# A change to a kernel

A Trainium2 kernel in raw Bass. Each change is traced through the code before it is run; then its result is given, and at the end why.

## The inputs

From the reference program:

~~~python
kernel_name = 'mk_adaln_ffn_d2_seqx_r4_87d449'
~~~

The reference program's inputs, by name, type and shape:

~~~text
x: float32 [64, 64, 1024]
cond_128: float32 [64, 128]
fside_S_0: float32 [64]
L0_cond_weight: float32 [64, 16, 9]
L0_cond_c_weight: float32 [64, 128]
L0_ffn_weight: float32 [1024, 1024]
L1_cond_W0: float32 [128, 128]
L1_cond_b0: float32 [128]
L1_cond_W1: float32 [128, 128]
L1_cond_b1: float32 [128]
L1_cond_W2: float32 [128, 8]
L1_cond_b2: float32 [8]
L1_cond_weight: float32 [8, 64, 64, 1]
L1_cond_bias_k: float32 [8, 64]
L1_ffn_W: float32 [1024, 1024]
L1_ffn_b: float32 [1024]
L1_ffn_A: float32 [1024, 32]
L1_ffn_Bmat: float32 [32, 1024]
L1_ffn_LiMEs: float32 [8, 32]
~~~

## The kernel

This version passes the check below. Parts that the changes do not touch are left out, as marked.

~~~python
from contextlib import ExitStack
import numpy as np
import concourse.bass as bass
from concourse import mybir
F32 = mybir.dt.float32
F16 = mybir.dt.float16
BF16 = mybir.dt.bfloat16
U32 = mybir.dt.uint32
I32 = mybir.dt.int32
ALU = mybir.AluOpType
ACT = mybir.ActivationFunctionType
AX = mybir.AxisListType
P = 128
B, CH, L = 64, 64, 1024
# ... lines 15 to 17 left out
MB = L // PH
MW = MB + 1
NT = B // 2
NL = L // P
HALF = L // 2
NK, HID = 8, 128
R, E = 32, 8
ZR = R + E
NTOK = B * CH
NANCH = NTOK // 2
NJ = NANCH // P
ZW = 64 + ZR
QMAX = 127.0
HALF_BIAS = 1536.0
MAGIC = 12582912.0 + 0x6600
EXPMASK = 0x7F800000
TOP = 13
X_TOP = 14
RING = 6
ORD = 4
KEPT = NT - ORD
SAVED = NT - RING
# ... lines 40 to 45 stand in the diff
SPLIT = 3 + LEAD
PHW = GRP * 2 * MW
BATCHES = ((0, 28), (28, 30), (30, NT))
PACK = {}
PACK_W = 0
for _name, _n in (("condT", B), ("w_ctx", GRP * P), ("fside", GRP), ("mw0", HID), ("mw1", HID), ("mw2", NK), ("mb01", 2), ("mb2", NK),
                  ("w8", NL * E), ("a", NL * R), ("limes", R), ("mixb", CH), ("limes4", 4 * R)):
    PACK[_name] = slice(PACK_W, PACK_W + _n)
    PACK_W += _n
PACK_1 = PACK["w8"].start
def program(nc, x, x_phases, conv_taps, pack, w_nat, w_rows, w_q, mix_w, mix_rows, w_b, b_ffn, out):
    ctx = ExitStack()
    with ctx:
        ctx.enter_context(nc.allow_non_contiguous_dma(reason="small weights"))
        def sb(name, shape, dt):
            return ctx.enter_context(nc.sbuf_tensor(name, shape, dt))
        sems = {}
        def sem(name):
            if name not in sems:
                sems[name] = ctx.enter_context(nc.semaphore(name))
            return sems[name]
# ... lines 67 to 69 left out
        ffn_wT = sb("ffn_wT", [P, 2, NL, L], F16)
        wq_nat = ffn_wT[:, :, :, :].rearrange("p a c l -> p (a c l)").bitcast(F32)
        ring = sb("ring", [P, RING, L], F32)
# ... lines 73 to 76 left out
        wqT = sb("wqT", [P, PH, L], BF16)
        wqT_flat = wqT[:, :, :].rearrange("p a l -> p (a l)").bitcast(F16)
        z_parts = wqT_flat[0:3 * R + 5, 0:NTOK]
        mix_home = sb("mix_home", [P, 4 * L], F32)
# ... lines 81 to 83 left out
        x_in = sb("x_in", [P, 3, L], F32)
# ... lines 85 to 87 left out
        x_part = split_flat[:, 0:2 * L].rearrange("p (a n) -> p a n", a=2)
        yb = sb("yb", [P, 2, 8, MB], F32)
        yv = sb("yv", [P, 8, MB], F32)
        yq_both = sb("yq_both", [P, 2, L], BF16)
        yq = yv[:, :, :].bitcast(F16).rearrange("p s (m w) -> p s m w", w=2)[:, :, :, 0]
        yqT = yq_both[:, :, :].rearrange("p a (s m) -> p a s m", s=PH)
        f_all = sb("f_all", [P, 2 * L + 8], F16)
        f_both = f_all[:, 0:2 * L].rearrange("p (a l) -> p a l", a=2)
        f16 = f_both[:, 0, :]
        abs_junk = f_all[:, L:2 * L].bitcast(BF16)
        phase_junk = f_all[:, L:2 * L + 8].bitcast(BF16)
        x1 = sb("x1", [P, 2, L], F32)
        wst = sb("wst", [P, 2, L], F32)
        wsc_b = sb("wsc_b", [P, L], F32)
        bias_b = sb("bias_b", [P, E], F32)
        x_more = sb("x_more", [P, 2, L], F32)
        row_bias = sb("row_bias", [P, L], F32)
# ... lines 105 to 170 left out
        unscale = sb("unscale", [P, NT], F32)
# ... lines 172 to 174 left out
        b_parts = sb("b_parts", [3 * R + 5, L], F16)
# ... lines 176 to 183 left out
        pair_top = sb("pair_top", [P, PAIRS], F32)
# ... lines 185 to 191 left out
        ps = ctx.enter_context(nc.psum_tensor("ps", [P, 8 * 512], F32))
        def bank(n, k=1):
            return ps[:, n * 512:(n + k) * 512]
        ps_conv, ps_mix, ps_tr, ps_small, ps_dense = bank(0, 2), bank(2, 2), bank(4), bank(5), bank(6, 2)
        ps_trh = ps_tr.bitcast(F16)
        ps_g = bank(2, 4)
        ends_dram = nc.dram_tensor("ends_scratch", [3, NT, P], F16, kind="Internal").ap()
        rows_dram = nc.dram_tensor("rows_scratch", [4, L], F16, kind="Internal").ap()
        aggb_dram = nc.dram_tensor("aggb_scratch", [B * CH], F32, kind="Internal").ap()
        x1_dram = nc.dram_tensor("x1_scratch", [NT, P, L], F32, kind="Internal").ap()
        x2_dram = nc.dram_tensor("x2_scratch", [SAVED, P, L], F32, kind="Internal").ap()
        def acc_bank(t, h):
            if t == 0:
                return bank(2 + h)
            return bank(6) if h == 0 and t < NT - 2 else bank(h)
        def agg_bank(j):
            return bank(3 + j % 2)
        def rank_bank(t):
            return bank(7) if t < NT - 4 else ps_tr
        def dense_bank(n, h):
            return bank(6 + h) if n % 2 == 0 else bank(h)
        def delta_bank(n, h):
            return bank(2 + 2 * (n % 2) + h)
        def pair_banks(j):
            return bank(6 + j % 2), bank(0), bank(7 - j % 2)
# ... lines 217 to 231 left out
        def xb(n):
            s = n % NXB
            if s == 0:
                return x_ph[:, 2, 0:L]
            if s < 4:
                return x_in[:, s - 1, :]
            return x1[:, s - 4, :] if s < 6 else wst[:, s - 6, :]
        def t_stage(q, r):
            return x_more[:, r, :] if q % 3 == 0 else stage_b[r] if q == 1 else wst[:, r, :]
        t_homes = (x_ph[:, :, :].rearrange("p s n -> p (s n)")[:, 0:2 * L].bitcast(F16), wqT_flat[:, NTOK:2 * NTOK],
                   mix_flat[:, 0:4 * L], mix_flat[:, 4 * L:8 * L])
# ... lines 243 to 248 left out
        def x_tile(j, i):
            return ring[:, x2_slot(ORD + 2 * j + i), :]
# ... lines 251 to 260 left out
        def _(sp):
            def load_wq(o):
                sp.dma_start(wq_nat[:, o * L:(o + 1) * L], w_q[o * P:(o + 1) * P, :]).then_inc(sem(f"wq_loaded{o}"), 16)
# ... lines 264 to 336 left out
            def fetch_x1(n):
                t = ORDER[n]
# ... lines 339 to 346 left out
                elif n < NXB:
                    sp.wait_ge(sem("t_lo_ready"), 6)
                else:
                    sp.wait_ge(sem(f"xb_moved{n % NXB}"), 32 * (n // NXB))
                sp.wait_ge(sem(f"x1_saved{t % 2}"), 16 * (t // 2 + 1))
                sp.dma_start(xb(n), x1_dram[t]).then_inc(sem(f"xb_moved{n % NXB}"), 16)
            def fetch_x2(n):
                t = ORDER[n]
                if n < RING + ORD:
                    sp.wait_ge(sem("dense_ready"), 2 * (n - RING) + 2)
                else:
                    sp.wait_ge(sem("s_lo_ready"), 2 * ((n - RING - ORD) // 2 + 1))
# ... lines 359 to 416 left out
        def _(pe):
            mm, tr = nc.tensor.matmul, nc.tensor.transpose
            def wq_transposed(o):
# ... lines 420 to 423 left out
                q = wq_nat[:, o * L:(o + 1) * L].bitcast(F16).rearrange("p (m e w) -> p e m w", e=PH, w=2)
                for e in range(PH):
                    last = tr(bank(6 + o % 2).bitcast(F16)[:, e * P:(e + 1) * P], q[:, e, :, 0], identh[:, :])
                last.then_inc(sem("wqT_psum"), 1)
            def wq_scales_out(h):
# ... lines 429 to 433 left out
                for o in range(4 * h, 4 * h + 4):
                    last = mm(ps_mix[:, o * P:(o + 1) * P], wq_scale[:, o:o + 1].to_broadcast([P, P]), ident[:, :], start=True, stop=True)
                last.then_inc(sem("wsc_psum"), 1)
            def agg_weights(j):
# ... lines 438 to 441 left out
                for n in range(4 * j, 4 * j + 4):
                    o = n % 2 * 8 * NT
                    last = mm(agg_bank(n // 2)[:, o:o + 8 * NT], kw[:, n * P:(n + 1) * P], att_sets.rearrange("p t s -> p (t s)"), start=True, stop=True)
                last.then_inc(sem("agg_psum"), 1)
            def split_conv(t):
# ... lines 447 to 451 left out
                lo, hi = slice(0, P // 2), slice(P // 2, P)
                here, there = slice(0, MB), slice(1, MW)
                parts = ((0, 0), (1, 0), (0, 1))
                def part(i, g, o, k, w, view, first=False, last=False):
                    a, n = parts[i]
                    return mm(ps_conv[o, g * 2 * MB:(g + 1) * 2 * MB], conv_h[k, n, g, w.start + o.start:w.start + o.stop], xp[k, a, g, :, view],
                              start=first and i == 0, stop=last and i == 2, skip_group_check=True)
                for g in range(GRP):
                    if g == 2:
                        wait(pe, "f_ready", 2 * t - 4)
                    for i in range(3):
                        part(i, g, lo, slice(0, P), slice(P, 2 * P), here, first=g % 2 == 0)
                        part(i, g, hi, slice(0, P), slice(0, P), there, first=g % 2 == 0)
                for g in range(2):
                    for i in range(3):
                        part(i, g, lo, hi, slice(0, P), there, last=g == 1)
                        part(i, g + 2, lo, lo, slice(0, P), there, last=g == 1)
                        part(i, g, hi, lo, slice(P, 2 * P), here, last=g == 1)
                        last = part(i, g + 2, hi, hi, slice(P, 2 * P), here, last=g == 1)
                last.then_inc(sem("conv_ready"), 1)
            def conv(t):
# ... lines 473 to 475 left out
                lo, hi = slice(0, P // 2), slice(P // 2, P)
                here, there = slice(0, MB), slice(1, MW)
                def part(g, o, k, w, view, first=False, last=False):
                    return mm(ps_conv[o, g * 2 * MB:(g + 1) * 2 * MB], conv_w[k, g, w.start + o.start:w.start + o.stop], xp[k, g, :, view],
                              start=first, stop=last, skip_group_check=True)
                for g in range(GRP):
                    if g == 2 and t > 3:
                        wait(pe, "f_ready", 2 * t - 4)
                    part(g, lo, slice(0, P), slice(P, 2 * P), here, first=g % 2 == 0)
                    part(g, hi, slice(0, P), slice(0, P), there, first=g % 2 == 0)
                for g in range(2):
                    part(g, lo, hi, slice(0, P), there, last=g == 1)
                    part(g + 2, lo, lo, slice(0, P), there, last=g == 1)
                    part(g, hi, lo, slice(P, 2 * P), here, last=g == 1)
                    last = part(g + 2, hi, hi, slice(P, 2 * P), here, last=g == 1)
# ... lines 491 to 493 left out
            def x_total(t):
# ... lines 495 to 498 left out
                mm(ps_small[:, 140:141], ones_b[:, :], top, start=True, stop=True).then_inc(sem("x_total_psum"), 1)
            def batch_total(n):
# ... lines 501 to 504 left out
                mm(ps_small[:, 142:142 + hi - lo], ones_b[:, :], tops, start=True, stop=True).then_inc(sem("total_psum"), 1)
# ... lines 506 to 514 left out
            def mix(t):
# ... lines 516 to 522 left out
                for k in range(NL):
                    for j in range(2):
                        for e in range(2):
                            b, l = slice(e * CH, (e + 1) * CH), k * P + j * 64
                            last = mm(bank(2 + e)[j * 64:(j + 1) * 64, k * CH:(k + 1) * CH], x1[b, t % 2, l:l + 64], mixT[b, t, :],
                                      start=True, stop=True)
                last.then_inc(sem("mix_ready"), 2)
            def int_product(t, h, lo=0, hi=PH):
# ... lines 531 to 540 left out
                for p in range(lo, hi):
                    last = mm(acc_bank(t, h), yqT[:, t % 2, p, :], wqT[:, p, h * HALF:(h + 1) * HALF], start=p == 0, stop=p == PH - 1)
# ... lines 543 to 552 left out
            def z_bias_sums():
                pe.wait_ge(sem("z_w_ready"), 1)
                for n, c in ((0, 0), (1, 64)):
                    for k in range(NL):
                        last = mm(bank(7)[64:ZW, 0:1], z_w[:, k, c:c + ZR], ones16[:, 0:1],
                                  start=n == 0 and k == 0, stop=n == 1 and k == NL - 1)
                last.then_inc(sem("z_col_psum"), 1)
            def rank_pair(t):
# ... lines 561 to 572 left out
                if t < KEPT:
                    for k in range(NL):
                        o = 64 * (k % 2)
                        last = mm(rank[o:o + ZR, 0:2 * P], z_f[:, k, :], x2_sums[:, s:s + 2, k, :],
                                  start=k < 2, stop=k >= NL - 2, skip_group_check=True)
                    last.then_inc(sem("z_psum"), 1)
                    return
                for k in range(NL):
                    mm(rank[0:ZW, 0:2 * P], z_w[:, k, :], x2_cols[:, s:s + 2, 0, k, :], start=k == 0, stop=False, skip_group_check=True)
                for k in range(NL):
                    o = 64 * (k % 2)
                    last = mm(rank[o:o + ZR, 0:2 * P], z_w[:, k, 0:ZR], x2_cols[:, s:s + 2, 1, k, :],
                              start=False, stop=k >= NL - 2, skip_group_check=True)
                last.then_inc(sem("z_psum"), 1)
            anchors = zT.rearrange("p (j a e) -> p j a e", a=P, e=2)
            def logits_out(j):
# ... lines 589 to 593 left out
                return mm(ps_small[:, o:o + 2 * E], anchors[0:ZR, j, :, 1], gate_w[:, :], start=True, stop=True)
            def dense(n, h, lo=0, hi=NL):
# ... lines 596 to 607 left out
                for k in range(lo, hi):
                    for i, (a, w) in enumerate(((0, 0), (0, 1), (1, 0))):
                        last = mm(o, x2_cols[:, x2_slot(n), a, k, :], ffn_wT[:, w, k, h * HALF:(h + 1) * HALF],
# ... lines 611 to 613 left out
            def warm(n):
                for _ in range(n):
                    mm(bank(3), ones_b[:, :], ones_b[:, :].unsqueeze(1).to_broadcast([P, 4, P]), start=True, stop=True)
# ... lines 617 to 619 left out
            for g in range(GRP):
                last = mm(ps_small[:, 128 + g * B:128 + (g + 1) * B], pk[:, PACK["w_ctx"]][:, g * P:(g + 1) * P],
                          pk[:, PACK["condT"]], start=True, stop=True)
            last.then_inc(sem("ctx_psum"), 1)
            mm(bank(2)[:, 0:B], pk[:, PACK["mw0"]], pk[:, PACK["condT"]], start=True, stop=True).then_inc(sem("mlp_psum"), 1)
            warm(2)
            pe.wait_ge(sem("h_act"), 1)
            mm(bank(2)[:, 64:64 + B], pk[:, PACK["mw1"]], h0[:, :], start=True, stop=True).then_inc(sem("mlp_psum"), 1)
            warm(2)
            pe.wait_ge(sem("h_act"), 2)
            mm(bank(2)[0:B, 128:128 + NK], h1[:, :], pk[:, PACK["mw2"]], start=True, stop=True).then_inc(sem("mlp_psum"), 1)
# ... lines 631 to 633 left out
            mm(bank(3)[:, 0:NT], att_rep[:, :, :, :].rearrange("b s k e -> b (s k e)"), pair_of[:, :], start=True, stop=True).then_inc(sem("mlp_psum"), 1)
            tr(bank(2)[0:NK, 192:192 + B], att_n[:, :], ident[0:B, 0:B]).then_inc(sem("mlp_psum"), 1)
# ... lines 636 to 643 left out
            mm(bank(2)[0:B, 256:256 + CH], attT[:, :], pk[0:NK, PACK["mixb"]], start=True, stop=True).then_inc(sem("mlp_psum"), 1)
            tr(bank(2)[0:R, 384:384 + E], pk[0:E, PACK["limes"]], ident[0:E, 0:E]).then_inc(sem("mlp_psum"), 1)
# ... lines 646 to 670 left out
            mm(ps_small[:, 300:309], s_top[:, 0:1].to_broadcast([9, P]), ident[0:9, 0:9], start=True, stop=True).then_inc(sem("s_top_psum"), 1)
# ... lines 672 to 678 left out
            for c in range(3, NT):
# ... lines 680 to 698 left out
                if c == W_BOUND + 1:
                    pe.wait_ge(sem("w_max_ready"), 2)
                    mm(ps_small[:, 300:301], w_top[:, 0:1].to_broadcast([1, P]), ident[0:1, 0:1], start=True, stop=True).then_inc(sem("w_top_psum"), 1)
# ... lines 702 to 750 left out
            mm(ps_small[:, 128:130], g_top[:, 0:1].to_broadcast([2, P]), ident[0:2, 0:2], start=True, stop=True).then_inc(sem("g_top_psum"), 1)
# ... lines 752 to 759 left out
            for i in range(4):
                for k in range(4):
                    q = slice(k * 32, (k + 1) * 32)
                    last = mm(bank(2 + k)[0:R, i * P:(i + 1) * P], limes_n[q, i, :], gateT[q, :], start=True, stop=True)
# ... lines 764 to 767 left out
            def z_top_out():
                pe.wait_ge(sem("z_top_ready"), 1)
                for i in range(2):
                    last = mm(ps_small[:, 128 + i * NT:128 + (i + 1) * NT], z_col4[:, i:i + 1].to_broadcast([NT, P]), ident[0:NT, 0:NT], start=True, stop=True)
                last.then_inc(sem("z_top_psum"), 1)
            def delta(n):
                t = ORDER[n]
                pe.wait_ge(sem("z_parts_ready"), (t // 8 + 1) % 4 + 1)
                if n == 0:
                    pe.wait_ge(sem("b_parts_ready"), 2)
                    pe.wait_ge(sem("b_rows_loaded"), 80)
                    pe.wait_ge(sem("z_rows_loaded"), 80)
                wait(pe, "delta_added", 2 * (n - 1))
                for h in range(2):
                    last = mm(delta_bank(n, h), z_parts[:, t * P:(t + 1) * P], b_parts[:, h * HALF:(h + 1) * HALF], start=True, stop=True)
                last.then_inc(sem("delta_ready"), 1)
            def x2_part(j, i, half):
                return lambda a, k: x_home(j, i)[:, a, (4 * half + k) * P:(4 * half + k + 1) * P]
            def s_part(j, i, s):
                return lambda a, k: s_home(j, i)[:, s, a, k * P:(k + 1) * P]
            def w_part_of(row, col):
# ... lines 789 to 798 stand in the diff
                pe.wait_ge(sem("x_lo_ready"), 2 * j + 2)
                wait(pe, "pair_folded", 7 * (j - 1) + 6 if j else 0)
                if j == 0:
                    pe.wait_ge(sem("folded"), 2 * ORD - 3)
                product(sum_a, x2_part(j, 0, 0), w_part_of(0, 0), True)
                for n in deltas[0]:
                    delta(n)
                pe.wait_ge(sem("s_lo_ready"), 2 * j + 2)
                wait(pe, "pair_folded", 7 * (j - 1) + 4 if j else 0)
                if j == 0:
                    pe.wait_ge(sem("t_lo_ready"), 8)
                    pe.wait_ge(sem("folded"), 2 * ORD - 1)
                product(sum_b, s_part(j, 1, 1), t_part(0, 0), True)
                for n in deltas[1]:
                    delta(n)
                pe.wait_ge(sem("pair_folded"), 7 * j + 1)
                product(sum_a, s_part(j, 0, 0), t_part(1, 1), False)
                for n in deltas[2]:
                    delta(n)
                pe.wait_ge(sem("pair_folded"), 7 * j + 2)
                product(sum_b, s_part(j, 0, 1), w_part_of(1, 1), False)
                for n in deltas[3]:
                    delta(n)
                pe.wait_ge(sem("pair_folded"), 7 * j + 3)
                product(sum_a, s_part(j, 1, 0), t_part(0, 1), False)
                for n in deltas[4]:
                    delta(n)
                if j == 0:
                    z_max_out()
                wait(pe, "pair_folded", 7 * j)
                product(sum_c, x2_part(j, 0, 1), w_part_of(1, 0), True)
                for n in deltas[5]:
                    delta(n)
# ... lines 832 to 846 stand in the diff
            def wq_out(o):
                act.wait_ge(sem("wqT_psum"), o + 1)
                A(wqT[:, :, o * P:(o + 1) * P], bank(6 + o % 2).bitcast(F16).rearrange("p (e c) -> p e c", e=PH),
                  ACT.Copy, bias=-HALF_BIAS).then_inc(sem("wqT_ready"), 1)
            def agg_out(j):
                act.wait_ge(sem("agg_psum"), j // 2 + 1)
                A(mixT[:, :, 16 * j:16 * j + 16].rearrange("p t (n s) -> p t n s", n=2), agg_bank(j).rearrange("p (n t s) -> p t n s", n=2, s=8), ACT.Copy).then_inc(sem("agg_ready"), 1)
            def row_sums(t):
                wait(act, "x1_ready", 2 * t + 2)
                wait(act, "xsum_ready", splits(t + 3 + LEAD))
                A(abs_junk, x1[:, t % 2, :], ACT.Abs, accum_out=t_sum[:, t:t + 1]).then_inc(sem("x1sum_ready"), 1)
            def phase_sums(t):
                act.wait_ge(sem(f"ph_loaded{ph_sem(t)}"), 16 * ph_count(t))
                wait(act, "x1sum_ready", min(t - LEAD - 3, SPLIT))
                wait(act, "xsum_ready", splits(t - 1))
                wait(act, "w_sum_ready", len([s for s in sum_steps if s < t - LEAD]))
# ... lines 863 to 873 left out
            def high(t, h):
# ... lines 875 to 881 left out
                if t < KEPT:
                    A(x2_sums[:, t % RING, :, h * CH:(h + 1) * CH], bank(2 + h).rearrange("p (c t) -> p c t", c=NL),
                      ACT.Copy).then_inc(sem("hi_ready"), 1)
                    return
                A(x2_cols[:, t % RING, 0, :, h * CH:(h + 1) * CH], bank(2 + h).rearrange("p (c t) -> p c t", c=NL),
# ... lines 887 to 917 left out
            def normalized(n):
                t, s = ORDER[n], x2_slot(n)
# ... lines 920 to 925 left out
            def x_high(j):
# ... lines 927 to 933 left out
                if j >= 3:
                    act.wait_ge(sem("prod_ready"), 7 * (j - 2))
                for i, lo in ((1, HALF), (0, 0)):
                    A(x_home(j, i)[:, 0, lo:L], x_tile(j, i)[:, lo:L], ACT.Copy).then_inc(sem("x_hi_ready"), 1)
            def s_high(j):
                wait(act, "prod_ready", 7 * (j - 2) + 5 if j >= 2 else 0)
# ... lines 940 to 948 left out
            def z_bias(k):
# ... lines 950 to 952 left out
                cols = zT[64:ZW, k * 1024:(k + 1) * 1024]
                A(cols, cols, ACT.Copy, scale=z_col[64:ZW, :]).then_inc(sem("z_bias_ready"), 1)
            mb01 = pk[:, PACK["mb01"]]
            act.wait_ge(sem("mlp_psum"), 1)
            A(h0[:, :], bank(2)[:, 0:B], ACT.Gelu, bias=mb01[:, 0:1]).then_inc(sem("h_act"), 1)
            act.wait_ge(sem("mlp_psum"), 2)
            A(h1[:, :], bank(2)[:, 64:64 + B], ACT.Gelu, bias=mb01[:, 1:2]).then_inc(sem("h_act"), 1)
# ... lines 960 to 964 left out
            A(attT[:, :], bank(2)[0:NK, 192:192 + B], ACT.Copy).then_inc(sem("attT_ready"), 1)
# ... lines 966 to 973 left out
            A(gate_w[0:R, E:2 * E], bank(2)[0:R, 384:384 + E], ACT.Copy).then_inc(sem("limesT_ready"), 1)
# ... lines 975 to 977 left out
            A(agg_b[:, :], bank(2)[0:B, 256:256 + CH], ACT.Copy).then_inc(sem("agg_b_ready"), 1)
# ... lines 979 to 982 left out
            A(wsc_b[:, 0:HALF], bank(2), ACT.Copy).then_inc(sem("wsc_ready"), 1)
# ... lines 984 to 988 left out
            for c in range(3, NT):
# ... lines 990 to 1005 left out
                if c == 5:
                    act.wait_ge(sem("z_col_psum"), 1)
                    A(z_col[64:ZW, :], bank(7)[64:ZW, 0:1], ACT.Copy).then_inc(sem("z_col_ready"), 1)
# ... lines 1009 to 1056 left out
            A(gateT, bank(2)[:, 0:P], ACT.Copy).then_inc(sem("gateT_ready"), 1)
            def z_high(i, k):
                act.wait_ge(sem("z_scaled"), i + 1)
                for n in range(2):
                    A(z_parts[n * R:(n + 1) * R, k * 1024:(k + 1) * 1024], zT[0:R, k * 1024:(k + 1) * 1024], ACT.Copy).then_inc(sem("z_high"), 1)
            def store(n, cols=slice(0, L), parts=7):
                if n < ORD:
                    act.wait_ge(sem("folded"), 2 * n + 2)
                else:
                    act.wait_ge(sem("pair_folded"), 7 * ((n - ORD) // 2) + parts)
                act.wait_ge(sem("delta_added"), 2 * n + 2)
                act.dma_start(out_t[ORDER[n]][:, cols], xb(n)[:, cols]).then_inc(sem(f"xb_moved{n % NXB}"), 16)
            x_high(1)
            s_high(1)
            z_high(0, 3)
            normalized(8)
            normalized(9)
            x_high(2)
# ... lines 1075 to 1081 stand in the diff
                    z_high(j // 2 + 1, j // 2)
                if j + 2 < PAIRS:
                    normalized(ORD + 2 * j + 4)
                    normalized(ORD + 2 * j + 5)
                    x_high(j + 2)
                for n in range(stored + due // 2, stored + due):
                    store(n)
# ... lines 1089 to 1099 stand in the diff
            g.memset(ones_b[:, :], 1.0).then_inc(sem("ones_ready"), 1)
            g.memset(ident[:, :], 0.0).then_inc(sem("ident_zero"), 1)
            g.memset(identb[:, :], 0.0).then_inc(sem("ident_zero"), 1)
            g.memset(identh[:, :], 0.0).then_inc(sem("ident_zero"), 1)
            pool.wait_ge(sem("ident_zero"), 3)
            for m in (ident, identb, identh):
                g.affine_select(out=m[:, :], in_=m[:, :], compare_op=ALU.not_equal, fill=1.0, base=0,
                                pattern=[[-1, P]], channel_multiplier=1).then_inc(sem("ident_ready"), 1)
            g.memset(ones16[:, :], 1.0)
            g.memset(z_w[:, :, :], 0.0).then_inc(sem("zeros_ready"), 1)
            def wq_round(o):
                pool.wait_ge(sem("wq_scaled"), 2 * o + 2)
                s = wq_nat[:, o * L:(o + 1) * L]
                g.tensor_scalar(s, s, wq_inv[:, o:o + 1], MAGIC, ALU.mult, ALU.add).then_inc(sem("wq_rounded"), 1)
            for o in range(NL):
                wq_round(o)
            def add_layer0(t, h):
# ... lines 1117 to 1122 left out
                s = slice(h * HALF, (h + 1) * HALF)
                g.tensor_tensor(x1[:, t % 2, s], x_in[:, t % 3, s], f16[:, s], ALU.add).then_inc(sem("x1_ready"), 1)
# ... lines 1125 to 1130 left out
            def t_sums(q, ops=(0, 1, 2, 3)):
                pool.wait_ge(sem("t_scaled"), 2 * q + 2)
                r0, r1 = t_stage(q, 0), t_stage(q, 1)
                lo, hi = slice(0, HALF), slice(HALF, L)
# ... lines 1135 to 1144 left out
            def x_low(j):
                for i, lo in ((1, HALF), (0, 0)):
                    pool.wait_ge(sem("x_hi_ready"), 2 * j + (1 if i else 2))
                    h = x_home(j, i)
                    g.tensor_tensor(h[:, 1, lo:L], x_tile(j, i)[:, lo:L], h[:, 0, lo:L], ALU.subtract).then_inc(sem("x_lo_ready"), 1)
            def s_sums(j):
                pool.wait_ge(sem("x_lo_ready"), 2 * j + 2)
                a, b = x_tile(j, 0), x_tile(j, 1)
                lo, hi = slice(0, HALF), slice(HALF, L)
                for i, (o, x, y, op) in enumerate(((b[:, hi], b[:, lo], b[:, hi], ALU.add), (b[:, lo], a[:, lo], b[:, lo], ALU.subtract),
# ... lines 1155 to 1187 left out
            for j in range(1, PAIRS):
# ... lines 1189 to 1192 left out
        def _(dve):
# ... lines 1194 to 1205 left out
            link(v.tensor_reduce(pair_of[:, :], of_pairs, AX.X, ALU.add))
            link(v.tensor_reduce(half_of[:, :], of_pairs.rearrange("b t e -> b e t"), AX.X, ALU.add))
            link(v.tensor_reduce(set_mask[:, :].rearrange("p (g b) -> p b g", b=2), ident[:, :].rearrange("p (b g c) -> p b g c", b=2, c=CG), AX.X, ALU.add))
            def wq_maxima(o):
                dve.wait_ge(sem(f"wq_loaded{o}"), 16)
                v.tensor_reduce(wq_max[:, o:o + 1], wq_nat[:, o * L:(o + 1) * L], AX.X, ALU.max, apply_absolute_value=True).then_inc(sem("wq_max_ready"), 1)
# ... lines 1212 to 1217 left out
            def channel_bias():
                dve.wait_ge(sem("ctx_psum"), 1)
                link(v.tensor_tensor(ybias[:, :, :, :], ps_small[:, 128:128 + GRP * B].rearrange("p (g t b) -> p t g b", g=GRP, b=2),
                                     pk[:, PACK["fside"]].unsqueeze(1).unsqueeze(3).to_broadcast([P, NT, GRP, 2]), ALU.add))
            def attention_logits():
                dve.wait_ge(sem("mlp_psum"), 3)
                v.tensor_tensor(att[:, :], bank(2)[0:B, 128:128 + NK], pk[0:B, PACK["mb2"]], ALU.add).then_inc(sem("att_logits_ready"), 1)
                dve.wait_ge(sem("att_logits_ready"), 1)
                v.tensor_reduce(att_s[:, 0:1], att[:, :], AX.X, ALU.max, negate=True).then_inc(sem("att_logits_ready"), 1)
            def attention():
                dve.wait_ge(sem("att_exp_ready"), 1)
                link(v.tensor_reduce(att_s[:, 1:2], att_e[:, :], AX.X, ALU.add))
# ... lines 1230 to 1233 left out
            def attention_sets():
                dve.wait_ge(sem("mlp_psum"), 4)
                v.tensor_tensor(att_sets, bank(3)[:, 0:NT].unsqueeze(2).to_broadcast([P, NT, 8]),
                                set_mask[:, :].unsqueeze(1).to_broadcast([P, NT, 8]), ALU.mult).then_inc(sem("att_logits_ready"), 1)
            def small_maxima():
# ... lines 1239 to 1243 left out
                for n, src in zip((0, 1, 2, 3, 4, 5, 7, 8), (pk[:, PACK["w8"]], pk[:, PACK["a"]], pk[0:E, PACK["limes"]], b_flat[:, :], bias_flat[:, :],
                                                             agg_b[:, :], kw_flat[:, :], wq_max[:, :])):
                    v.tensor_reduce(s_max[0:{2: E, 5: B}.get(n, P), n:n + 1], src, AX.X, ALU.max, apply_absolute_value=True).then_inc(sem("s_max_ready"), 1)
            def small_scales():
                dve.wait_ge(sem("s_top_psum"), 2)
                link(v.tensor_scalar(scal[:, 0:1], ps_small[:, 307:308], 1.0, None, ALU.mult))
                link(v.tensor_scalar(f_scal[:, 0:1], ps_small[:, 308:309], 1.01 * L * QMAX, None, ALU.mult))
                link(v.tensor_scalar(s_exp[:, :], ps_small[:, 300:307], 1e-20, None, ALU.max))
                link(v.tensor_scalar(s_exp[:, :].bitcast(U32), s_exp[:, :].bitcast(U32), EXPMASK, None, ALU.bitwise_and))
                v.tensor_scalar(s_up[:, :].bitcast(I32), s_exp[:, :].bitcast(I32), -1.0, float((254 + TOP) << 23), ALU.mult, ALU.add).then_inc(sem("s_scale_ready"), 1)
                v.tensor_scalar(s_down[:, :].bitcast(I32), s_exp[:, :].bitcast(I32), float(-(TOP << 23)), None, ALU.add).then_inc(sem("s_scale_ready"), 1)
# ... lines 1255 to 1265 left out
            def conv_bias(t):
# ... lines 1267 to 1271 left out
                if t < SPLIT:
                    v.tensor_tensor(yb[:, t % 2, :, :], sets, bias, ALU.add).then_inc(sem("yb_ready"), 1)
                else:
                    v.scalar_tensor_tensor(yb[:, t % 2, :, :], sets, x_down[:, t:t + 1], bias, ALU.mult, ALU.add).then_inc(sem("yb_ready"), 1)
# ... lines 1276 to 1289 left out
            def scales(t):
                wait(dve, "max_psum", t + 1)
                v.tensor_scalar(yscale[:, :], ps_small[:, 128:136], 1.0 / QMAX, 1e-30, ALU.mult, ALU.max).then_inc(sem("scale_ready"), 1)
                v.tensor_tensor_reduce(tok_junk[:, :], ps_small[:, 128:136], (set_mask if t < SPLIT else set_mask_s)[:, :], scale=1.0 / QMAX, scalar=0.0,
                                       op0=ALU.mult, op1=ALU.add, accum_out=tok_scale[:, t:t + 1]).then_inc(sem("scale_ready"), 1)
# ... lines 1295 to 1297 left out
            def layer0(t, h):
# ... lines 1299 to 1303 left out
                s = slice(h * HALF, (h + 1) * HALF)
# ... lines 1305 to 1308 left out
            def phase_scale(t):
                dve.wait_ge(sem("x_scale_ready"), 3 * splits(t) - 2)
                link(v.tensor_scalar(x_bound[:, 1:2].bitcast(U32), x_bound[:, 0:1].bitcast(U32), EXPMASK, None, ALU.bitwise_and))
                v.tensor_scalar(x_up[:, t:t + 1].bitcast(I32), x_bound[:, 1:2].bitcast(I32), -1.0, float((254 + X_TOP) << 23), ALU.mult, ALU.add).then_inc(sem("x_scale_ready"), 1)
                v.tensor_scalar(x_down[:, t:t + 1].bitcast(I32), x_bound[:, 1:2].bitcast(I32), float(-(X_TOP << 23)), None, ALU.add).then_inc(sem("x_scale_ready"), 1)
# ... lines 1314 to 1316 left out
            def batch_sums(n):
# ... lines 1318 to 1323 left out
                v.scalar_tensor_tensor(t_sum[:, lo:hi], tok_scale[:, lo:hi], f_scal[:, 0:1], x_sum[:, lo:hi], ALU.mult, ALU.add).then_inc(sem("tile_sum_ready"), 1)
# ... lines 1325 to 1328 left out
            def batch_scale(n):
# ... lines 1330 to 1332 left out
                v.tensor_scalar(t_up[:, lo:hi].bitcast(I32), bound[:, 1, lo:hi].bitcast(I32), -1.0, float((254 + TOP) << 23), ALU.mult, ALU.add).then_inc(sem("t_ready"), 1)
                v.tensor_scalar(t_down[:, lo:hi].bitcast(I32), bound[:, 1, lo:hi].bitcast(I32), float(-(TOP << 23)), None, ALU.add).then_inc(sem("t_ready"), 1)
            def w_abs(k):
                dve.wait_ge(sem(f"w_loaded{k % 2}"), 16 * (k // 2 + 1))
                v.tensor_reduce(w_part[:, k:k + 1], wst[:, k % 2, :], AX.X, ALU.add, apply_absolute_value=True).then_inc(sem("w_abs_ready"), 1)
# ... lines 1338 to 1341 left out
            def low(t, h):
# ... lines 1343 to 1346 left out
                cols = slice(h * CH, (h + 1) * CH)
                v.scalar_tensor_tensor(x2_cols[:, t % RING, 1, :, cols], bank(2 + h).rearrange("p (k t) -> p k t", k=NL),
                                       t_up[:, t:t + 1], x2_cols[:, t % RING, 0, :, cols],
                                       ALU.mult, ALU.subtract).then_inc(sem("lo_ready"), 1)
            def rank_out(t):
                if t < KEPT:
                    dve.wait_ge(sem("z_psum"), t // 2 + 1)
                    dve.wait_ge(sem("z_bias_ready"), t // 8 + 1)
                    cols = slice(t * P, (t + 2) * P)
                    link(v.tensor_tensor(z_lo[:, :], rank_bank(t)[64:ZW, 0:2 * P], zT[64:ZW, cols], ALU.add))
                    v.tensor_tensor(zT[0:ZR, cols], rank_bank(t)[0:ZR, 0:2 * P], z_lo[:, :], ALU.add).then_inc(sem("z_ready"), 2)
                    return
                for i in range(2):
# ... lines 1360 to 1363 left out
                    cols = slice((t + i) * P, (t + i + 1) * P)
                    link(v.scalar_tensor_tensor(z_lo[:, 0:P], rank_bank(t)[64:ZW, i * P:(i + 1) * P], t_down[64:ZW, t + i:t + i + 1], zT[64:ZW, cols],
                                           ALU.mult, ALU.add))
                    v.scalar_tensor_tensor(zT[0:ZR, cols], rank_bank(t)[0:ZR, i * P:(i + 1) * P], t_down[0:ZR, t + i:t + i + 1],
                                           z_lo[:, 0:P], ALU.mult, ALU.add).then_inc(sem("z_ready"), 1)
# ... lines 1369 to 1371 left out
            def pair_scales():
                each = t_down[:, 0:KEPT].rearrange("p (j e) -> p j e", e=2)
                link(v.tensor_tensor(pair_top[:, :], each[:, :, 0], each[:, :, 1], ALU.max))
                link(v.tensor_scalar(pair_down[:, :].rearrange("p (j e) -> p j e", e=2), pair_top[:, :].unsqueeze(2).to_broadcast([P, PAIRS, 2]),
                                     2.0, None, ALU.mult))
                link(v.tensor_scalar(unscale[:, 0:KEPT], pair_down[:, :], w_down[:, 0:1], None, ALU.mult))
                v.tensor_scalar(pair_inv[:, :].bitcast(I32), pair_down[:, :].bitcast(I32), -1.0, float(254 << 23), ALU.mult, ALU.add).then_inc(sem("pair_inv_ready"), 1)
# ... lines 1379 to 1384 left out
            def fold(n, h):
                dve.wait_ge(sem("dense_ready"), 2 * n + h + 1)
                dve.wait_ge(sem(f"xb_moved{n}"), 16)
                t = ORDER[n]
                buf = xb(n)[:, h * HALF:(h + 1) * HALF]
                v.scalar_tensor_tensor(buf, dense_bank(n, h), unscale[:, t:t + 1], buf, ALU.mult, ALU.add).then_inc(sem("folded"), 1)
# ... lines 1391 to 1425 left out
            v.tensor_copy(wsc_b[:, HALF:L], bank(3)).then_inc(sem("wsc_ready"), 1)
            layer0(0, 1)
            small_scales()
            for c in range(3, NT):
# ... lines 1430 to 1452 left out
                if c == W_BOUND + 1:
# ... lines 1454 to 1456 left out
                    v.tensor_scalar(w_up[:, :].bitcast(I32), w_exp[:, :].bitcast(I32), -1.0, float((253 + TOP) << 23), ALU.mult, ALU.add).then_inc(sem("w_scale_ready"), 1)
                    v.tensor_scalar(w_down[:, :].bitcast(I32), w_exp[:, :].bitcast(I32), float(-((TOP - 1) << 23)), None, ALU.add).then_inc(sem("w_scale_ready"), 1)
# ... lines 1459 to 1508 left out
            link(v.tensor_scalar(unscale[:, KEPT:NT], t_down[:, KEPT:NT], w_down[:, 0:1], None, ALU.mult))
# ... lines 1510 to 1519 left out
            link(v.tensor_tensor(h_log, h_log, bias_b[:, 0:E].unsqueeze(1).to_broadcast([P, NJ, E]), ALU.add))
# ... lines 1521 to 1531 left out
            link(v.tensor_tensor(lg, h_log, d_log, ALU.add))
# ... lines 1533 to 1535 left out
            link(v.tensor_reduce(gsm[:, 1, :], ex, AX.X, ALU.add))
# ... lines 1537 to 1543 left out
            link(v.tensor_scalar(flat(mk), flat(mk), 1.0, None, ALU.add))
            link(v.reciprocal(flat(mk), flat(mk)))
            link(v.tensor_tensor(wt, pr, mk, ALU.mult))
            link(v.tensor_reduce(gsm[:, 3, :], wt, AX.X, ALU.add))
            link(v.tensor_scalar(gsm[:, 4, :], gsm[:, 3, :], 1e-9, None, ALU.add))
# ... lines 1549 to 1557 left out
                dve.wait_ge(sem("z_mixed"), i + 1)
                v.tensor_reduce(z_max[:, 8 * k:8 * k + 8], zT[0:R, k * 1024:(k + 1) * 1024].rearrange("p (t c) -> p t c", c=P),
                                AX.X, ALU.max, apply_absolute_value=True).then_inc(sem("z_max_ready"), 1)
            def ends():
                dve.wait_ge(sem("agg_b_loaded"), 32)
                v.tensor_scalar(row_ends[:, 0, :], mixb_row[:, :], z_col4[:, 3:4], None, ALU.mult).then_inc(sem("row_ends_ready"), 1)
                v.tensor_scalar(row_ends[:, 2, :], z_col4[:, 2:3].to_broadcast([NT, P]), s_down[0:NT, 4:5], None, ALU.mult).then_inc(sem("row_ends_ready"), 1)
                dve.wait_ge(sem("row_ends_ready"), 2)
                v.scalar_tensor_tensor(row_ends[:, 1, :], mixb_row[:, :], z_col4[:, 3:4], row_ends[:, 0, :], ALU.mult, ALU.subtract).then_inc(sem("row_ends_ready"), 1)
            def z_scale(k):
                zk = zT[0:R, k * 1024:(k + 1) * 1024].rearrange("p (t c) -> p t c", c=P)
                v.tensor_tensor(zk, zk, z_up[0:R, 8 * k:8 * k + 8].unsqueeze(2).to_broadcast([R, 8, P]), ALU.mult).then_inc(sem("z_scaled"), 1)
            def z_low(i, k):
                dve.wait_ge(sem("z_high"), 2 * i + 2)
                s = slice(k * 1024, (k + 1) * 1024)
                v.tensor_tensor(z_parts[2 * R:3 * R, s], zT[0:R, s], z_parts[0:R, s], ALU.subtract).then_inc(sem("z_parts_ready"), 1)
            def add_delta(n, folds):
# ... lines 1575 to 1580 stand in the diff
                    buf = xb(n)[:, h * HALF:(h + 1) * HALF]
                    v.scalar_tensor_tensor(buf, delta_bank(n, h), unscale_d[:, t:t + 1], buf, ALU.mult, ALU.add).then_inc(sem("delta_added"), 1)
            def pair_fold(j, i, after=0, deltas=0):
                a, b, c = pair_banks(j)
                n1, n2 = ORD + 2 * j, ORD + 2 * j + 1
                src, n, h = ((a, n1, 0), (b, n2, 1), (a, n1, 1), (b, n1, 1), (a, n2, 1), (c, n1, 0), (a, n2, 0))[i]
                dve.wait_ge(sem("prod_ready"), 7 * j + i + 1)
                dve.wait_ge(sem(f"xb_moved{n % NXB}"), 32 * (n // NXB) + 16)
                if after:
                    dve.wait_ge(sem("pair_folded"), 7 * j + after)
                wait(dve, "delta_added", deltas)
                t = ORDER[n]
                buf = xb(n)[:, h * HALF:(h + 1) * HALF]
                v.scalar_tensor_tensor(buf, src, unscale[:, t:t + 1], buf, ALU.mult, ALU.add).then_inc(sem("pair_folded"), 1)
            fold(3, 0)
            z_product(3)
            z_maxima(0, 3)
            z_product(0)
            pair_fold(0, 0)
            z_maxima(1, 0)
            z_product(1)
            pair_fold(0, 1)
            z_maxima(2, 1)
            z_product(2)
            pair_fold(0, 2)
            z_maxima(3, 2)
            pair_fold(0, 3, after=3)
            fold(3, 1)
            pair_fold(0, 4, after=2)
# ... lines 1610 to 1614 left out
            link(v.tensor_scalar(z_col4[:, 2:3].bitcast(I32), z_col4[:, 0:1].bitcast(I32), -1.0, float(254 << 23), ALU.mult, ALU.add))
            v.tensor_scalar(z_col4[:, 1:2], z_col4[:, 2:3], z_unit[0:NT, 0:1], None, ALU.mult).then_inc(sem("z_top_ready"), 1)
            link(v.tensor_scalar(z_col4[:, 3:4], z_col4[:, 2:3], w_down[0:NT, 0:1], None, ALU.mult))
            pair_fold(0, 5, after=1)
            dve.wait_ge(sem("z_top_psum"), 2)
            link(v.tensor_scalar(z_both[:, :, :].rearrange("p a t -> p (a t)"), ps_small[:, 128:128 + 2 * NT], 1.0, None, ALU.mult))
            z_scale(3)
            ends()
            pair_fold(0, 6)
            z_low(0, 3)
            pair_fold(1, 0)
            pair_fold(1, 1)
            pair_fold(1, 2)
            add_delta(0, 7)
            pair_fold(1, 3, after=3)
            add_delta(1, 7)
            pair_fold(1, 4, after=2)
            add_delta(2, 7)
            z_scale(0)
            pair_fold(1, 5, after=1)
# ... lines 1635 to 1650 stand in the diff
                pair_fold(j, 5, after=1)
                if j in (2, 4):
# ... lines 1653 to 1669 stand in the diff
    from concourse import mybir as _mybir
    from concourse.bass_utils import run_bass_kernel_spmd as _run
    f = {name: _np.ascontiguousarray(a) for name, a in inputs.items()}
    xs = f["x"].reshape(NT, 2, GRP, CG, MB, PH).transpose(0, 5, 3, 2, 1, 4)
    phases = _np.zeros((NT, PH, CG, GRP, 2, MW), _np.float32)
    phases[:, 0:4, :, 0:2, :, 0:MB] = xs[:, 0:4, :, 0:2]
    phases[:, 4:8, :, 0:2, :, 1:MW] = xs[:, 4:8, :, 0:2]
    phases[:, 4:8, :, 2:4, :, 0:MB] = xs[:, 0:4, :, 2:4]
    phases[:, 0:4, :, 2:4, :, 1:MW] = xs[:, 4:8, :, 2:4]
    wc = f["L0_cond_weight"].reshape(GRP, CG, CG, TAPS)[:, :, :, ::-1].transpose(2, 0, 3, 1)
    taps = _np.zeros((PH, CG, GRP, 16, CG), _np.float32)
    for p in range(PH):
        v = (p + 4) % PH
        taps[p, :, 0:2, v:v + TAPS] = wc[:, 0:2]
        taps[v, :, 2:4, v:v + TAPS] = wc[:, 2:4]
    mix_rows = _np.zeros((2, GRP, NK, 2, NL, 2, CH), _np.float32)
# ... lines 1686 to 1712 left out
    args.append(nc.dram_tensor("out", (B, CH, L), F32, kind="ExternalOutput").ap())
# ... lines 1714 to 1716 left out
~~~

## The check

Each version is built for the chip and then run in the instruction-level simulator with its race detector on. The run must end, and the outputs must be finite and agree with the reference within bounds. A version can fail by a data race, a semaphore race, a deadlock, NaN or inf, wrong values, a read of memory that it has not written, or a refusal by the build. The simulator fills memory that was never written with NaN and refuses most reads of bytes that still belong to an earlier tile.

## Change 1, to the kernel above

~~~diff
--- before.py
+++ after.py
@@ -40,6 +40,7 @@
 ORDER = tuple(range(KEPT, NT)) + tuple(range(SAVED, KEPT)) + tuple(range(SAVED))
 NXB = 8
 PAIRS = KEPT // 2
+THREES = 8
 W_ABS, W_BOUND, W_SUMS, W_SPLIT, W_TURN = 3, 12, 13, 14, 27
 T_SCALE, T_SUMS = 29, 30
 LEAD = 3
@@ -789,10 +790,10 @@
                 return lambda w, k: ffn_wT[:, w, 4 * row + k, col * HALF:(col + 1) * HALF]
             def t_part(r, col):
                 return lambda w, k: t_home(k)[:, w, r, col * HALF:(col + 1) * HALF]
-            def product(b, left, right, fresh):
+            def product(b, left, right, fresh, cols=slice(0, HALF)):
                 for k in range(4):
                     for i, (a, w) in enumerate(((0, 0), (0, 1), (1, 0))):
-                        last = mm(b, left(a, k), right(w, k), start=fresh and k == 0 and i == 0, stop=k == 3 and i == 2, skip_group_check=True)
+                        last = mm(b[:, cols], left(a, k), right(w, k)[:, cols], start=fresh and k == 0 and i == 0, stop=k == 3 and i == 2, skip_group_check=True)
                 last.then_inc(sem("prod_ready"), 1)
             def pair(j, deltas):
                 sum_a, sum_b, sum_c = pair_banks(j)
@@ -832,15 +833,19 @@
                 if j == 0:
                     z_top_out()
                 pe.wait_ge(sem("pair_folded"), 7 * j + 5)
-                product(sum_a, x2_part(j, 1, 1), t_part(1, 0), False)
+                if j < PAIRS - 1:
+                    product(sum_a, x2_part(j, 1, 1), t_part(1, 0), False)
+                else:
+                    product(sum_a, x2_part(j, 1, 1), t_part(1, 0), False, slice(0, HALF // 2))
+                    product(sum_a, x2_part(j, 1, 1), t_part(1, 0), False, slice(HALF // 2, HALF))
             pair(0, ((), (), (), (), (), ()))
             pair(1, ((), (), (0,), (1,), (2,), (3,)))
-            for j in range(2, PAIRS - 3):
+            for j in range(2, THREES):
                 pair(j, ((2 * j,), (2 * j + 1,), (), (), (), ()))
-            for j in range(PAIRS - 3, PAIRS - 1):
-                n = 2 * (PAIRS - 3) + 3 * (j - PAIRS + 3)
+            for j in range(THREES, PAIRS - 1):
+                n = 2 * THREES + 3 * (j - THREES)
                 pair(j, ((n,), (n + 1,), (n + 2,), (), (), ()))
-            pair(PAIRS - 1, ((), (NT - 4,), (), (NT - 3,), (NT - 2,), (NT - 1,)))
+            pair(PAIRS - 1, ((NT - 1,), (), (), (), (), ()))
         @block.scalar
         def _(act):
             A = nc.scalar.activation
@@ -1075,7 +1080,7 @@
             s_high(2)
             stored = 0
             for j in range(1, PAIRS):
-                due = (4, 2, 2, 2, 2, 2, 2, 2, 2, 2, 3, 3, 2)[j - 1]
+                due = (4, 2, 2, 2, 2, 2, 2, 2, 2, 3, 3, 2, 2)[j - 1]
                 for n in range(stored, stored + due // 2):
                     store(n)
                 if j in (1, 3, 5):
@@ -1089,11 +1094,13 @@
                 stored += due
                 if j + 2 < PAIRS:
                     s_high(j + 2)
+            store(NT - 2, slice(HALF, L), 4)
             store(NT - 1, slice(HALF, L), 5)
-            store(NT - 2, parts=6)
-            store(NT - 1, slice(0, HALF))
+            store(NT - 2, slice(0, HALF), 6)
+            store(NT - 1, slice(0, HALF // 2), 7)
+            store(NT - 1, slice(HALF // 2, HALF), 8)
             for s in range(NXB):
-                act.wait_ge(sem(f"xb_moved{s}"), 32 * len(range(s, NT, NXB)) + (16 if s == (NT - 1) % NXB else 0))
+                act.wait_ge(sem(f"xb_moved{s}"), 32 * len(range(s, NT, NXB)) + {(NT - 2) % NXB: 16, (NT - 1) % NXB: 32}.get(s, 0))
         @block.gpsimd
         def _(pool):
             g = nc.gpsimd
@@ -1575,6 +1582,8 @@
                 dve.wait_ge(sem("delta_ready"), n + 1)
                 if n < ORD:
                     dve.wait_ge(sem("folded"), 2 * n + 2)
+                else:
+                    dve.wait_ge(sem(f"xb_moved{n % NXB}"), 32 * (n // NXB) + 16)
                 wait(dve, "pair_folded", folds)
                 t = ORDER[n]
                 for h in range(2):
@@ -1635,16 +1644,17 @@
             add_delta(3, 7)
             pair_fold(1, 6)
             for j in range(2, PAIRS - 1):
-                late = j >= PAIRS - 3
-                n = 2 * min(j, PAIRS - 3) + 3 * max(j - PAIRS + 3, 0)
+                late = j >= THREES
+                n = 2 * min(j, THREES) + 3 * max(j - THREES, 0)
+                own = n + 2 >= ORD + 2 * j
                 pair_fold(j, 0)
-                add_delta(n, 7 * j)
-                pair_fold(j, 1)
-                add_delta(n + 1, 7 * j)
-                pair_fold(j, 2)
+                add_delta(n, 7 * j + (1 if own else 0))
+                pair_fold(j, 1, deltas=2 * n + 2 if own else 0)
+                add_delta(n + 1, 7 * j + (2 if own else 0))
+                pair_fold(j, 2, deltas=2 * n + 4 if own else 0)
                 if late:
-                    add_delta(n + 2, 7 * j)
-                pair_fold(j, 3, after=3)
+                    add_delta(n + 2, 7 * j + (3 if own else 0))
+                pair_fold(j, 3, after=3, deltas=2 * n + 6 if own else 0)
                 if j in (2, 4, 6):
                     z_low(j // 2, j // 2 - 1)
                 pair_fold(j, 4, after=2)
@@ -1653,17 +1663,18 @@
                     z_scale(j // 2)
                 pair_fold(j, 6)
             j = PAIRS - 1
-            pair_fold(j, 0)
-            pair_fold(j, 1)
-            add_delta(NT - 4, 7 * j)
+            pair_fold(j, 0, deltas=2 * NT - 2)
+            add_delta(NT - 1, 7 * j)
+            pair_fold(j, 1, deltas=2 * NT)
             pair_fold(j, 2)
             pair_fold(j, 3, after=3)
-            add_delta(NT - 3, 7 * j)
             pair_fold(j, 4, after=2)
-            add_delta(NT - 2, 7 * j + 4)
-            pair_fold(j, 5, after=1, deltas=2 * NT - 2)
-            add_delta(NT - 1, 7 * j + 5)
-            pair_fold(j, 6, deltas=2 * NT)
+            pair_fold(j, 5, after=1)
+            for q in range(2):
+                dve.wait_ge(sem("prod_ready"), 7 * j + 7 + q)
+                cols, t = slice(q * (HALF // 2), (q + 1) * (HALF // 2)), ORDER[NT - 1]
+                buf = xb(NT - 1)[:, cols]
+                v.scalar_tensor_tensor(buf, pair_banks(j)[0][:, cols], unscale[:, t:t + 1], buf, ALU.mult, ALU.add).then_inc(sem("pair_folded"), 1)
 def kernel(**inputs):
     import numpy as _np
     import concourse.bacc as _bacc
~~~

### Trace

1. The hunks in order.
 - Constants: `THREES = 8`.
 - PE `product`: gains `cols`, which slices both the bank and the moving operand.
 - PE `pair`: the last product on `sum_a` is split into two 256-column products when j = PAIRS-1, giving one extra `prod_ready`. The delta schedule changes to two per pair for j=2..7, three for j=8..12, and delta 31 in pair 13.
 - ACT: the `due` tuple changes, the tail stores change, and the final `xb_moved` waits change.
 - DVE `add_delta`: an `xb_moved` wait is added for n >= 4.
 - DVE pair loop: `own` shifts the fold and delta counts.
 - DVE last pair: the last fold is split in two and reads `pair_banks(j)[0]` in column halves.

2. Constants: NT=32, KEPT=28, PAIRS=14, SAVED=26, so ORDER is 28..31, 26, 27, 0..25. Pair j owns n=4+2j and 5+2j. Delta coverage on PE: pair 1 takes 0..3; j=2..7 takes 4..15; j=8 takes 16,17,18; j=9 19,20,21; j=10 22,23,24; j=11 25,26,27; j=12 28,29,30; pair 13 takes 31. The DVE formula `2 * min(j, THREES) + 3 * max(j - THREES, 0)` gives the same: j=2 gives 4, j=8 gives 16, j=12 gives 28. Every delta occurs once, in order.

3. Is a delta added to a tile before an earlier DVE write to it has completed? `own` is `n + 2 >= ORD + 2 * j`. j=8: 18 >= 20 is false; j=9: 21 >= 22 is false; both wait for 7j folds, which cover pairs up to j-1, and their deltas belong to those pairs. For j=10 (24 >= 24), `own` is true.
 - j=10: `add_delta(24, 73)` follows folds 0 and 2 of pair 10, the only ones so far on tile 24. Fold 3 waits `delta_added` >= 50 = 2*24+2.
 - j=11: fold 0 writes 26h0, then `add_delta(26, 79)` after fold 1. Its required earlier fold is count 78, which is covered. Fold 2 (26h1) waits 54. `add_delta(27, 80)` covers fold 1 (27h1), and fold 3 waits 56.
 - j=12: `add_delta(28, 85)` covers 28h0; fold 1 waits 58; `add_delta(29, 86)` covers 29h1; fold 2 waits 60; `add_delta(30, 87)` touches a fresh tile; fold 3 waits 62.
 The later folds use `after=3`, 2 and 1. These same-engine chains close.

4. Is xb(30) loaded when pair 12 adds its delta? Slot 6 holds 6, 14, 22, 30. The new wait is 32*3+16=112: four loads (64) and three stores (48). The load of 30 itself waits for 96, so the count is exact. Delta 31 waits for 112 on slot 7 likewise.

5. Can the new order deadlock? The stores by iteration are: j=1 0..3, then two each through j=9 (18,19), j=10 20,21,22, j=11 23,24,25, j=12 26,27, j=13 28,29; the sum is 30. `store(22)` at j=10 needs `pair_folded` 70 and `delta_added` 46, which DVE gives after `pair_fold(10, 0)`. `store(25)` at j=11 needs 77 and 52, which the first delta of pair 11 gives. It precedes `s_high(13)`, which only pair 13 uses. Load 30 needs store 22, one iteration earlier than pair 12. PE's `delta(30)` waits for `delta_added` 58, available after fold 0 of pair 12. Product 3 of pair 12 waits for fold 86, which needs only delta 28. No cycle appears. SP's fetch order is left out; its printed x2 waits reach at most `s_lo_ready` 22, from pair 10.

6. Delta banks: `bank(2 + 2 * (n % 2) + h)` alternates 2,3 and 4,5, and `wait(pe, "delta_added", 2 * (n - 1))` covers delta n-2. `z_parts_ready` for n=22 (t=16) needs 4, given by `z_low(3, 2)` at j=6. Neither is a problem.

7. Tail stores. `store(30, HALF.., 4)` waits for 95, past folds 2 and 3 on 30h1. `store(31, HALF.., 5)` waits for 96, past folds 1 and 4. `store(30, lower, 6)` waits for 97, past folds 0 and 5. The quarters of 31 wait for 98 and 99, one per split fold. Final counts: slot 6 has 64+48+32=144, and the wait is 128+16. Slot 7 has 64+48+48=160, and the wait is 128+32. Both are exact totals.

8. Last pair on DVE. `pair_fold(13, 0, deltas=62)` follows delta 30. `add_delta(31, 91)` comes next, and fold 1 waits for 64. The split folds write 31h0, last written by delta 31 and already waited for. Their `prod_ready` values 98 and 99 match the two PE increments (91+7 and 91+8). The operands are fp32 PSUM and SBUF, with two tensor inputs of which one is PSUM, which is legal.

9. Last pair in PSUM. `pair_banks(13)` is (bank 7, bank 0, bank 6), so `sum_a` is bank 7. PE waits for `pair_folded` 96, then issues 12 matmuls on columns 0:256 of bank 7, incrementing `prod_ready` to 98. It then issues, with no wait between, 12 matmuls on columns 256:512 of the same bank 7. `start=False` keeps the accumulation bits, so the values are sound. Who else touches bank 7 meanwhile?

10. DVE runs `dve.wait_ge(sem("prod_ready"), 7 * j + 7 + q)`. With q=0 it passes at 98, when only the first half is complete. It then reads `pair_banks(j)[0][:, cols]`, columns 0:256 of bank 7 on all 128 partitions. PE is at that moment writing columns 256:512 of bank 7, also on all 128 partitions. The bytes differ, but bank and quadrants are the same. The Trainium skill's PSUM page states that a TensorE write and a VectorE read on one bank and quadrant collide even at disjoint columns, and that guarding must be by bank and quadrant.

11. Could timing keep them apart? Twelve 256-column matmuls at about 107 ns warm last about 1.3 us. The first-half product gives DVE a similar time to finish fold 5, whose source bank 6 was ready before it. DVE is therefore free when 98 arrives, and its read lands inside the second-half product. No semaphore orders PE's second half after that read. Before the change, fold 6 read bank 7 after the last matmul of the kernel.

12. Do the other folds do this? Folds 0, 2 and 4 read `sum_a`, and PE waits for `pair_folded` 7j+1, 7j+3 (through product 4) and 7j+5 before writing it again. Fold 1 of `sum_b` is guarded by 7j+2. Only the split breaks the bank discipline.

13. Weighing: the delta and store rescheduling closes at every count. The remaining fault is the unordered PE write and DVE read of bank 7 in pair 13, which the schedule makes near certain. Values would still be right if the check looked only at bytes, which leaves some chance of a pass. The forecast is a PSUM bank conflict.

Verdict before the run: it fails with a data race (chance of passing: 35 in 100).

### Result

The version failed with a data race.

~~~text
PsumBankConflict: PSUM bank conflict (core 0): DVE READ(ps) and the earlier PE WRITE(ps) both use PSUM bank 7, partitions 0-31, and nothing orders them: the earlier instruction is PE instruction #4982 and engine DVE is only synchronized with PE instructions through #4970.
Prior Instruction I-6447 :  PE Matmult out=[dt.float32@ps_set+3840:[[4096, 128], [1, 256]]] in=[dt.float16@mix_home_set+5376:[[8192, 128], [1, 256]], dt.float16@yb_set+3968:[[4096, 128], [1, 128]]] start_tensor_calc=False stop_tensor_calc=True tile_size=(128, 128) tile_position=(0, 0)  update:S[prod_ready]++1
Current Instruction I-10440 : DVE TensorScalarPtr wait:S[prod_ready]>=98 out=[dt.float32@wst_set+1024:[[2048, 128], [1, 256]]] in=[dt.float32@ps_set+3584:[[4096, 128], [1, 256]], dt.float32@unscale_set+25:[[32, 128], [1, 1]], dt.float32@wst_set+1024:[[2048, 128], [1, 256]]] op0=AluOpType.mult reverse0=False op1=AluOpType.add reverse1=False apply_transpose=False is_tensor_scalar_addr=False is_scalar_tensor_tensor=True is_tensor_tensor_scan=False negate_second_output=False  update:S[pair_folded]++1
~~~

## Trying a fix

Steps 9 and 10 found this. DVE I-10440 reads offset 3584 after `prod_ready` 98; PE #4982, I-6447, writes 3840, also bank 7, and is twelve matmuls past #4970. The first read must wait for 99; making PE wait instead would delay the second product.

~~~diff
--- before.py
+++ after.py
@@ -1672,5 +1672,5 @@
             pair_fold(j, 5, after=1)
             for q in range(2):
-                dve.wait_ge(sem("prod_ready"), 7 * j + 7 + q)
+                dve.wait_ge(sem("prod_ready"), 7 * j + 8)
                 cols, t = slice(q * (HALF // 2), (q + 1) * (HALF // 2)), ORDER[NT - 1]
                 buf = xb(NT - 1)[:, cols]
~~~

PE increments `prod_ready` seven times in each of 13 pairs and eight times in the last, so 99 is reached and marks its last write to bank 7. Both half folds then read a quiet bank, and the split folds and quarter stores remain. PE waits for neither half fold, so no cycle arises. The main risk is a hidden fault in the tail stores, whose counts in step 7 add up to the final waits. Chance of passing: 90 in 100.

The patched version passed the check.

The pass confirms that ordering the first half fold after both products removes the conflict; the patched version was not run on a chip. The patch cures the fault. It gives up the overlap of that fold with the second product, so PE's split now serves no reader, while the split folds and quarter stores remain. A PE wait for `pair_folded` 98 between the two products, with the folds' old waits for 98 and 99 kept, was another place; it was not tried.

## Why change 1 failed

The rule is in the message and on the Trainium skill's PSUM page: two engines must be ordered by bank and quadrant, not by address. Before the change one product and one increment covered the whole bank, so the wait of fold 6 also ordered its read after the last write there.

A chip would be harmed wherever the accesses overlap: the skill page reports error 1004 and mostly wrong data for colliding readers.

The trace in hindsight. The forecast was right. Step 10 decided it, and the message confirms steps 9 and 10.

Step 5 has one false count: "Load 30 needs store 22, one iteration earlier than pair 12". Store 22 is issued in iteration 10, two earlier; the absence of a cycle is unaffected. Step 5 also leaves SP's fetch order open, since those lines are left out. Step 11's overlap, and step 13's "near certain", rest on estimated times; the missing order needs neither. The patched version keeps the same delta schedule and tail stores, and the check found no fault there.

To carry over. When one PSUM product is split so that another engine can drain the first part early, check that the parts lie in different banks or in different 32-partition quadrants, or that a wait orders the later matmuls and the read; disjoint columns of one bank are not enough.
